# A change to a kernel

A Trainium2 kernel in raw Bass. Each change is traced through the code before it is run; then its result is given, and at the end why.

## The inputs

From the reference program:

~~~python
kernel_name = 'mk_vit_tower_d1_tok_img768_r4_8af5f6'
~~~

The reference program's inputs, by name, type and shape:

~~~text
x: float32 [32, 3, 96, 96]
L0_tok_proj_w: float32 [192, 768]
L0_tok_proj_b: float32 [192]
L0_attn_ww1: float32 [2304, 192]
L0_attn_ww2: float32 [192, 768]
L0_attn_bb2: float32 [192]
L0_attn_sx1: float32 []
L0_attn_zx1: float32 []
L0_attn_sw1: float32 []
L0_attn_zw1: float32 []
L0_attn_sq: float32 []
L0_attn_zq: float32 []
L0_attn_sk: float32 []
L0_attn_zk: float32 []
L0_attn_sa: float32 []
L0_attn_za: float32 []
L0_attn_sv: float32 []
L0_attn_zv: float32 []
L0_attn_sx2: float32 []
L0_attn_zx2: float32 []
L0_attn_sw2: float32 []
L0_attn_zw2: float32 []
L0_ffn_Wg: float32 [192, 4]
L0_ffn_bg: float32 [4]
L0_ffn_W1: float32 [4, 192, 768]
L0_ffn_b1: float32 [4, 768]
L0_ffn_W2: float32 [4, 768, 192]
L0_ffn_b2: float32 [4, 192]
~~~

## The kernel

This version passes the check below. Parts that the changes do not touch are left out, as marked.

~~~python
from contextlib import ExitStack
import concourse.bass as bass
from concourse import mybir
F32 = mybir.dt.float32
BF16 = mybir.dt.bfloat16
F16 = mybir.dt.float16
I16 = mybir.dt.int16
I32 = mybir.dt.int32
U32 = mybir.dt.uint32
ALU = mybir.AluOpType
ACT = mybir.ActivationFunctionType
AX = mybir.AxisListType
P = 128
ROUND = 1.5 * 2.0 ** 23
QMAX = 15.0
EPS = 1e-5
WSCALE = 64.0
YB = 4
NCONST = 3 + 4 + 3 + 4 + 12 + 1 + 12 + 4
X1, W1Q, QQ, KQ, AQ, VQ, X2, W2Q = range(8)
def vit_kernel(nc, patches_d, proj_w_d, proj_b_d, quant_d, ww1_d, ww2_d, bb2_d,
               gate_w_d, gate_b_d, w1_d, b1_d, w2_d, b2_d, out_d):
    _, TT, KE, _ = patches_d.shape
    T = TT * P
    E = proj_w_d.shape[2]
    EC = E // 2
    TAIL = E - P
    NTOK = 36
    IMGS = T // NTOK
    PAIRS = IMGS // 2
    HEADS, DH = 12, 64
    INNER = HEADS * DH
    HB = INNER // P
    _, NEXP, HM = b1_d.shape
    HID = HM * P
    CH = 288
    CI = CH // NTOK
    CHUNKS = T // CH
    PPC = PAIRS // CHUNKS
    HT = HEADS * NTOK
    TRI = 3
    TR = TRI * NTOK
    TRIS = HEADS // TRI
    G3 = HEADS // (2 * TRI)
    SG = 2 * TRIS
    SLOT_TILES = (T + NEXP * (P - 1)) // P
    SLOTS = (NEXP - 1) * T + SLOT_TILES * P
    BLANKS = 3
    EARLY_GATES = 3
    WAVES = [(0, 5), (5, 7), (7, TT)]
    IDX = 2 * E + TAIL
    ROW = IDX + 4
    HI, LO = 2 * E, 2 * E + 2 * P
    QG, VG = HB // 2, PPC
    with ExitStack() as ctx:
        def sb(name, shape, dt=F32):
            return ctx.enter_context(nc.sbuf_tensor(name, shape, dt))
        def sem(name):
            return ctx.enter_context(nc.semaphore(name))
        def psum(name, shape):
            return ctx.enter_context(nc.psum_tensor(name, shape, F32))
        lin_bank = [psum(f"lin_bank{i}", [P, 2, 512]) for i in range(2)]
        score_bank = psum("score_bank", [P, 512])
        probT_bank = psum("probT_bank", [P, 512])
        head_bank = psum("head_bank", [P, 2, 512])
        proj_bank = [score_bank[:, SG * NTOK:SG * NTOK + E]] * (TT - 1) + [lin_bank[0][:, 0, 0:E]]
        xnT_bank = [probT_bank[:, 256:512]] * (TT - 1) + [lin_bank[1][:, 0, 0:256]]
        emb_bank = [head_bank[:, 0], head_bank[:, 1], score_bank[:]]
        xqT_bank = probT_bank[0:EC].bitcast(BF16)[:, 0:2 * 3 * P].rearrange("p (c n) -> p c n", c=2)
        up_bank = [lin_bank[i // 2][:, i % 2] for i in range(4)]
        slotT_bank = [score_bank[:], probT_bank[:]]
        down_bank = [head_bank[:, 0], head_bank[:, 1]]
        count_bank = [lin_bank[0][:, half, 0:(TT + 1) * 4].rearrange("p (t e) -> p t e", e=4) for half in (1, 1, 0)]
        gate_early = score_bank[:, 480:480 + EARLY_GATES * 4].rearrange("p (t e) -> p t e", e=4)
        gate_late = lin_bank[1][:, 1, 0:TT * 4].rearrange("p (t e) -> p t e", e=4)
        patches = sb("patches", [P, TT, KE, P])
        proj_w = sb("proj_w", [P, KE, E])
        proj_b = sb("proj_b", [P, E])
        bb2 = sb("bb2", [P, E])
        quant = sb("quant", [P, 16])
        early = sb("early", [P, 6 * INNER])
        ww1 = early[0:EC].rearrange("p (c n) -> p c n", c=2)
        ww1q = sb("ww1q", [EC, 2, 3 * INNER], BF16)
        ww2 = sb("ww2", [P, HB, E])
        ww2q = sb("ww2q", [P, HB, E], BF16)
        inv = sb("inv", [P, 8])
        zr = sb("zr", [P, 8])
# ... lines 88 to 94 left out
        before = sb("before", [P, P], BF16)
# ... lines 96 to 111 left out
        QROW = G3 * CI * 4 * TR
# ... lines 113 to 117 left out
        VB = 2 * PPC - 1
# ... lines 119 to 131 left out
        gate_w = sb("gate_w", [EC, 2, NEXP])
        gate_b = sb("gate_b", [P, NEXP])
        prio = sb("prio", [P, NEXP])
        earlier = sb("earlier", [P, NEXP, NEXP])
        tile_no = sb("tile_no", [P, SLOT_TILES])
        logit = sb("logit", [P, TT, NEXP])
        isbest = sb("isbest", [P, TT, NEXP])
        best = sb("best", [P, TT])
# ... lines 140 to 176 left out
        slots_d = nc.dram_tensor("slots", (SLOTS, ROW), F32).ap()
        (quant_in, proj_in, bias_in, bb2_in, ww2_in, gate_in, b12_in, blank_out,
         scattered) = map(sem, (
             "quant_in", "proj_in", "bias_in", "bb2_in", "ww2_in", "gate_in", "b12_in",
             "blank_out", "scattered"))
        stored = [sem(f"stored{b}") for b in range(YB)]
        w1_in = [sem(f"w1_in{e}") for e in range(NEXP)]
        w2_in = [sem(f"w2_in{e}") for e in range(NEXP)]
        patch_in = [sem(f"patch_in{t}") for t in range(TT)]
        ww1_in = [sem(f"ww1_in{s}") for s in range(3)]
        xs_in = [sem(f"xs_in{j}") for j in range(SLOT_TILES)]
        pool_step, nought_ok, ident_ok, pad_ok, qpad_ok, blank_ok, const_ok, setup, scales_ok, psum_clear = map(sem, (
            "pool_step", "nought_ok", "ident_ok", "pad_ok", "qpad_ok", "blank_ok", "const_ok", "setup", "scales_ok", "psum_clear"))
        w_int, w_quant, emb_ps, h_ok, stat_ok, aggr_ok, var_ok, rstd_ok, rscale_ok, norm_ok, xq_ok = map(sem, (
            "w_int", "w_quant", "emb_ps", "h_ok", "stat_ok", "aggr_ok", "var_ok", "rstd_ok", "rscale_ok",
            "norm_ok", "xq_ok"))
        hb_ok, xqT_ps, xqT_ok = map(sem, ("hb_ok", "xqT_ps", "xqT_ok"))
        lin_ps, lin_int, q_ok, k_ok, v_ok = map(sem, ("lin_ps", "lin_int", "q_ok", "k_ok", "v_ok"))
        s_ps, mx_ok, dif_ok, ex_ok, den_ok, rden_ok, aint_ok, aq_ok = map(sem, (
            "s_ps", "mx_ok", "dif_ok", "ex_ok", "den_ok", "rden_ok", "aint_ok", "aq_ok"))
        aT_ps, aT_ok, o_ps, o_int, o_ok = map(sem, ("aT_ps", "aT_ok", "o_ps", "o_int", "o_ok"))
        pr_ps, h2_ok, xn_ok, xhi_ok, xlo_ok, xnT_ps, xnT_ok, gate_ps = map(sem, (
            "pr_ps", "h2_ok", "xn_ok", "xhi_ok", "xlo_ok", "xnT_ps", "xnT_ok", "gate_ps"))
        whi_ok, wlo_ok, route, onehot_ok, count_ps, logit_ok, slot_ok, slot_row_ok, expert_ok = map(sem, (
            "whi_ok", "wlo_ok", "route", "onehot_ok", "count_ps", "logit_ok", "slot_ok", "slot_row_ok", "expert_ok"))
        slotT_ps, slotT_ok, up_ps, g_ok, ghi_ok, glo_ok, down_ps, res_ok, y_ok = map(sem, (
            "slotT_ps", "slotT_ok", "up_ps", "g_ok", "ghi_ok", "glo_ok", "down_ps", "res_ok", "y_ok"))
        STEPS = PAIRS + 7
        def lin_groups(i):
            if i == -1:
                return [("q", 0, n) for n in range(QG)] + [("k", 0, n) for n in range(QG)]
            out = []
            c, r = divmod(i, PPC)
            if i < 2:
                out += [("v", 0, n) for n in range(i * VG // 2, (i + 1) * VG // 2)]
            if c + 1 < CHUNKS:
                if r == 0:
# ... lines 214 to 216 left out
                if r >= 2:
                    out += [("v", c + 1, n) for n in range((r - 2) * VG // 2, (r - 1) * VG // 2)]
            return out
        def tiles_at(i, delay):
            return [t for t in range(TT) if i - delay == 4 + min(2 * t, PAIRS - 2)]
        lin_no, lin_order = {}, []
        for i in range(-1, STEPS):
            for x in lin_groups(i):
                lin_no[x] = len(lin_order)
                lin_order.append(x)
        SPLITS = [(1, e, c) for e in range(NEXP) for c in range(2)] + [(2, e, c) for e in range(NEXP) for c in range(2)]
        EARLY, AHEAD = 2 * NEXP, 6
        def split_views(n):
            which, e, c = SPLITS[n]
            if which == 1:
                return w1f[:, e, c], w1[:, e, 2 * c], w1[:, e, 1 + c]
            ms = slice(c * HM // 2, (c + 1) * HM // 2)
            return w2f[:, e, ms], w2[:, e, ms, 0], w2[:, e, ms, 1]
        def splits_at(i):
            return [n for n in range(AHEAD, len(SPLITS)) if i == (1 + n - AHEAD if n < EARLY else 7 + n)]
        CHOOSE_AT, COUNT_AT, PLACE_AT = {17: 0, 20: 1}, {17: 0, 21: 1}, {18: 0, 21: 1}
        WCH = [(s, c) for s in range(3) for c in range(2)] + [(3, c) for c in range(2)]
        def weight_views(n):
            s, c = WCH[n]
            if s < 3:
                cols = slice(s * INNER, (s + 1) * INNER)
                return W1Q, ww1[:, c, cols], wint[0:EC, n % 2], ww1q[:, c, cols]
            ms = slice(c * HB // 2, (c + 1) * HB // 2)
            return W2Q, ww2[:, ms], wint[:, n % 2, 0:HB // 2 * E].rearrange("p (m n) -> p m n", n=E), ww2q[:, ms]
        def load_experts(engine):
            return nc.values_load_multi_w_load_instructions(expert[0:1, :], engines=[engine], min_val=0, max_val=NEXP - 1,
                                                            skip_runtime_bounds_check_because=(
                                                                "between one and all experts have started at a tile"))[1]
        def groups(x):
            return x.rearrange("p (h n) -> p h n", n=NTOK)
        block = ctx.enter_context(nc.Block())
        @block.sync
        def _(sp):
# ... lines 255 to 264 left out
            sp.dma_start(ww2[:], ww2_d).then_inc(ww2_in, 16)
            sp.dma_start(gate_w[:], gate_w_d).then_inc(gate_in, 16)
            sp.dma_start(gate_b[:], gate_b_d.partition_broadcast(P)).then_inc(gate_in, 16)
            for e in range(NEXP):
                sp.wait_ge(emb_ps, 2 * e + 2)
                sp.dma_start(w1f[:, e, 0], w1_d[0:P, e]).then_inc(w1_in[e], 16)
                for half in range(2):
                    sp.dma_start(w1f[half * TAIL:(half + 1) * TAIL, e, 1], w1_d[P:E, e]).then_inc(w1_in[e], 16)
            sp.dma_start(b1[:], b1_d).then_inc(b12_in, 16)
            sp.dma_start(b2[:], b2_d.rearrange("e n -> (e n)").partition_broadcast(P)).then_inc(b12_in, 16)
# ... lines 275 to 279 left out
            for e in range(NEXP):
                sp.wait_ge(wlo_ok, 2 * e + 2)
                sp.dma_start(w2f[:, e], w2_d[:, e]).then_inc(w2_in[e], 16)
            sp.wait_ge(wlo_ok, len(SPLITS))
            sp.wait_ge(slot_row_ok, 1)
            at = nc.values_load_multi_w_load_instructions(slot_row[0:1, :], engines=[mybir.EngineType.SP], min_val=0,
                                                          max_val=SLOTS - P, skip_runtime_bounds_check_because=(
# ... lines 287 to 291 left out
        def _(pool):
            gp = nc.gpsimd
            steps = [0]
            def step(ins):
                steps[0] += 1
                ins.then_inc(pool_step, 1)
                pool.wait_ge(pool_step, steps[0])
# ... lines 299 to 306 left out
            def add_bias(t):
                if t == 0:
                    pool.wait_ge(bb2_in, 16)
                pool.wait_ge(norm_ok, t + 1)
                gp.tensor_tensor(row[:, t, 0:E], row[:, t, 0:E], bb2[:], ALU.add).then_inc(hb_ok, 1)
            for t in range(TT):
                pool.wait_ge(var_ok, t + 1)
# ... lines 314 to 337 left out
            def scale(t):
                pool.wait_ge(var_ok, TT + t + 1)
                gp.tensor_tensor(rstd[:, t:t + 1], veps[:, t:t + 1], nhalf[:], ALU.pow).then_inc(rstd_ok, 1)
            def scatter(w, t0, t1):
                pool.wait_ge(blank_out, 16 * BLANKS)
                pool.wait_ge(const_ok, NCONST)
                pool.wait_ge(xlo_ok, t1)
                pool.wait_ge(xhi_ok, 2 * t1)
                pool.wait_ge(slot_ok, w + 1)
                for t in range(t0, t1):
                    gp.indirect_dma_start(out=slots_d, out_offset=bass.IndirectOffsetOnAxis(ap=slot[:, t:t + 1], axis=0),
                                          in_=row[:, t, :], in_offset=None,
                                          bounds_check=SLOTS - 1, oob_is_err=False).then_inc(scattered, 16)
            for t in range(TT):
                scale(t)
                if t == 6:
                    scatter(0, 0, 3)
            scatter(0, 3, 5)
            scatter(1, 5, 7)
            scatter(2, 7, TT)
            for j in range(SLOT_TILES):
                pool.wait_ge(y_ok, j + 1)
                gp.indirect_dma_start(out=out_d, out_offset=bass.IndirectOffsetOnAxis(
                                          ap=xs[:, j, IDX:IDX + 1].bitcast(I32), axis=0),
                                      in_=yo[:, j % YB, :], in_offset=None,
                                      bounds_check=T - 1, oob_is_err=False).then_inc(stored[j % YB], 16)
            for b in range(YB):
                pool.wait_ge(stored[b], 16 * (SLOT_TILES // YB))
        @block.scalar
        def _(act):
            a = nc.scalar
            def weights(n):
                s, w, wi, _ = weight_views(n)
                if WCH[n][0] < 3:
                    act.wait_ge(ww1_in[WCH[n][0]], 16)
                if n >= 2:
                    act.wait_ge(w_quant, n - 1)
                a.activation(wi, w, ACT.Copy, scale=inv[0:w.shape[0], s:s + 1]).then_inc(w_int, 1)
            def tokens_T(c):
                act.wait_ge(xqT_ps, c + 1)
                off = c * CH % P
                a.copy(xqT[:, :, c * CI:(c + 1) * CI, 0:NTOK],
                       xqT_bank[:, :, off:off + CH].rearrange("p c (i n) -> p c i n", n=NTOK)).then_inc(xqT_ok, 1)
            def linear(x):
                kind, c, n = x
                j = lin_no[x]
                bank = lin_bank[j % 2]
                act.wait_ge(lin_ps, j + 1)
                if kind == "v":
                    p = c * PPC + n
                    if p == 0:
                        act.wait_ge(w_quant, len(WCH))
                    if p >= 2:
                        act.wait_ge(v_ok, p - 1)
                    a.activation(vint[:, p % 2].rearrange("p (s n) -> p s n", s=2), bank[:, :, 0:INNER // 2],
                                 ACT.Copy, scale=rv).then_inc(lin_int, 1)
                    return
                if c >= 1 and n == 0:
                    act.wait_ge(q_ok if kind == "q" else k_ok, 2 * c if kind == "q" else c)
                if kind == "k":
                    a.activation(kint[:, 2 * n:2 * n + 2], bank[:, :, 0:CH], ACT.Copy, scale=rk).then_inc(lin_int, 1)
                    return
                a.activation(qint[:, :, :, n], bank[:, :, 0:CH].rearrange(
                                 "p g (i n) -> p g i n", n=NTOK), ACT.Copy, scale=rq).then_inc(lin_int, 1)
            def split_high(n):
                if n < EARLY:
                    act.wait_ge(w1_in[SPLITS[n][1]], 48)
                else:
                    act.wait_ge(w2_in[SPLITS[n][1]], 16)
                w, whi, _ = split_views(n)
                a.activation(whi, w, ACT.Copy, scale=WSCALE).then_inc(whi_ok, 1)
            act.wait_ge(nought_ok, 1)
            blocks = q[:].rearrange("p b n -> p (b n)").bitcast(F32)
# ... lines 411 to 427 left out
            weights(7)
            for n in range(AHEAD):
                split_high(n)
            for i in range(STEPS):
                if i < PAIRS:
                    b = i % 2
                    act.wait_ge(dif_ok, i + 1)
# ... lines 435 to 441 left out
                p = i - 2
                if 0 <= p < PAIRS:
                    act.wait_ge(o_ps, p + 1)
                    if p >= 4 and p % 2 == 0:
                        act.wait_ge(o_ok, p // 2 - 1)
                    dst = oint[:, p // 2 % 2, :, (p % 2) * 2 * NTOK:(p % 2 + 1) * 2 * NTOK]
# ... lines 448 to 456 left out
                p = i - 1
                if 0 <= p < PAIRS:
                    act.wait_ge(aT_ps, p + 1)
                    if p >= 2:
                        act.wait_ge(o_ps, p - 1)
                    a.copy(aT[:, p % 2], probT_bank[:, 0:HT // 2].bitcast(BF16)).then_inc(aT_ok, 1)
                for t in tiles_at(i, 3):
                    act.wait_ge(xnT_ps, t + 1)
                    if t >= 2:
                        act.wait_ge(gate_ps, t - 1)
                    a.copy(xnT[:, t % 2], xnT_bank[t][0:EC].rearrange(
                        "p (c n) -> p c n", c=2)).then_inc(xnT_ok, 1)
                for n in splits_at(i):
                    split_high(n)
            act.wait_ge(const_ok, 1)
            a.activation(warm[:], nhalf[0:1], ACT.Gelu)
            act.wait_ge(b12_in, 32)
            act.wait_ge(expert_ok, 1)
            experts = load_experts(mybir.EngineType.Activation)
            for j, e in enumerate(experts):
                for m in range(HM):
                    n = j * HM + m
                    act.wait_ge(up_ps, n + 1)
                    if j >= 2 and m == 0:
                        act.wait_ge(glo_ok, 2 * (j - 1))
                    a.activation(g[:, j % 2, m], up_bank[n % 4][:, 0:P], ACT.Gelu, scale=1.0 / WSCALE,
                                 bias=b1[:, bass.ds(e, 1), m]).then_inc(g_ok, 1)
        @block.vector
        def _(dve):
            d = nc.vector
            steps = [0]
            def step(ins):
                steps[0] += 1
                ins.then_inc(setup, 1)
                dve.wait_ge(setup, steps[0])
            def mul(out, x, y):
                step(d.tensor_tensor(out, x, y, ALU.mult))
# ... lines 494 to 496 left out
            step(d.reciprocal(inv[:], scl))
            step(d.tensor_scalar(zr[:], zero, ROUND, ROUND, ALU.add, ALU.subtract))
            step(d.tensor_scalar(lo[:], zr[:], -1.0, None, ALU.mult))
            step(d.tensor_scalar(hi[:], zr[:], -1.0, QMAX, ALU.mult, ALU.add))
            mul(sxw, scl[:, X1:X1 + 1], scl[:, W1Q:W1Q + 1])
            mul(rq, sxw, inv[:, QQ:QQ + 1])
# ... lines 503 to 510 left out
            def clip(out, x, s, n=P, base=0):
                return d.tensor_scalar(out, x, lo[base:base + n, s:s + 1], hi[base:base + n, s:s + 1],
                                       ALU.max, ALU.min)
            def weights(n):
                s, w, wi, wq = weight_views(n)
                dve.wait_ge(w_int, n + 1)
                clip(wq, wi, s, w.shape[0]).then_inc(w_quant, 1)
            def moments(t, n):
                d.bn_stats(stats[:, n % 2], row[:, t, 0:E]).then_inc(stat_ok, 1)
            def variance(t, n):
                dve.wait_ge(stat_ok, n + 1)
                d.bn_aggr(mv[:, t], stats[:, n % 2]).then_inc(aggr_ok, 1)
            def guard(t, n):
                dve.wait_ge(aggr_ok, n + 1)
                d.tensor_scalar(veps[:, t:t + 1], mv[:, t, 1:2], EPS, None, ALU.add).then_inc(var_ok, 1)
            def token_scale(t):
                dve.wait_ge(rstd_ok, t + 1)
                d.tensor_tensor(rscale[:, t:t + 1], rstd[:, t:t + 1], inv[:, X1:X1 + 1], ALU.mult).then_inc(rscale_ok, 1)
            def round_tokens(t):
                dve.wait_ge(rscale_ok, t + 1)
                d.tensor_scalar(xint[:, t % 2], row[:, t, 0:E], mv[:, t, 0:1], rscale[:, t:t + 1],
                                ALU.subtract, ALU.mult).then_inc(norm_ok, 1)
            def clip_tokens(t):
                dve.wait_ge(norm_ok, t + 1)
                clip(xq[:, t], xint[:, t % 2], X1).then_inc(xq_ok, 1)
            def linear(x):
# ... lines 537 to 547 left out
                elif kind == "k":
                    if c >= 2:
                        dve.wait_ge(s_ps, (c - 1) * PPC)
                    clip(k[:, c % 2], kint[:], KQ).then_inc(k_ok, 1)
                else:
                    p = c * PPC + n
                    if p >= VB:
                        dve.wait_ge(o_ps, p - VB + 1)
                    clip(v[:, p % VB], vint[:, p % 2], VQ).then_inc(v_ok, 1)
            def clips_of(i):
                return [x for x in lin_groups(i) if x[0] == "v" or x[2] == QG - 1]
            def split_low(n):
                w, whi, wlo = split_views(n)
                dve.wait_ge(whi_ok, n + 1)
                rows = slice(TAIL if SPLITS[n][0] == 1 and SPLITS[n][2] else 0, P)
                d.scalar_tensor_tensor(wlo[rows], w[rows], WSCALE, whi[rows], ALU.mult, ALU.subtract).then_inc(wlo_ok, 1)
            for t in range(TT):
                dve.wait_ge(emb_ps, t + 1)
                if t == 0:
                    dve.wait_ge(bias_in, 16)
                d.tensor_tensor(row[:, t, 0:E], emb_bank[t % 3][:, 0:E], proj_b[:], ALU.add).then_inc(h_ok, 1)
                if t >= 1:
                    token_scale(t - 1)
# ... lines 571 to 586 left out
            clip_tokens(TT - 1)
            for n in range(TT - 2, len(WCH)):
                weights(n)
            routed = [0]
            def rstep(ins):
                routed[0] += 1
                ins.then_inc(route, 1)
                dve.wait_ge(route, routed[0])
            def each_expert(x, n):
                return x.unsqueeze(2).to_broadcast([P, n, NEXP])
            def each_tile(x, n):
                return x.unsqueeze(1).to_broadcast([P, n, NEXP])
            def choose(w):
                t0, t1 = WAVES[w]
                n, ts = t1 - t0, slice(t0, t1)
                if w == 0:
                    dve.wait_ge(gate_in, 32)
                    dve.wait_ge(const_ok, NCONST)
                dve.wait_ge(gate_ps, t1)
                if w == 0:
                    rstep(d.tensor_tensor(logit[:, 0:EARLY_GATES], gate_early[:, 0:EARLY_GATES],
                                          each_tile(gate_b[:], EARLY_GATES), ALU.add))
                late_ts = slice(max(t0, EARLY_GATES), t1)
                d.tensor_tensor(logit[:, late_ts], gate_late[:, late_ts],
                                each_tile(gate_b[:], t1 - late_ts.start), ALU.add).then_inc(logit_ok, 1)
                dve.wait_ge(logit_ok, w + 1)
                rstep(d.tensor_reduce(best[:, ts], logit[:, ts], AX.X, ALU.max))
                rstep(d.tensor_tensor(isbest[:, ts], logit[:, ts], each_expert(best[:, ts], n), ALU.is_equal))
                rstep(d.tensor_tensor(logit[:, ts], isbest[:, ts], each_tile(prio[:], n), ALU.mult))
                rstep(d.tensor_reduce(best[:, ts], logit[:, ts], AX.X, ALU.max))
                d.tensor_tensor(onehot[:, ts], logit[:, ts], each_expert(best[:, ts], n), ALU.is_equal).then_inc(onehot_ok, 1)
            def place_wave(w):
                ts = slice(*WAVES[w])
                counts = count_bank[w]
                dve.wait_ge(onehot_ok, w + 1)
                dve.wait_ge(count_ps, w + 1)
                rstep(d.tensor_tensor(place[:, ts], counts[:, ts], onehot[:, ts], ALU.mult))
                rstep(d.tensor_reduce(slot_f[:, ts], place[:, ts], AX.X, ALU.add))
                d.tensor_copy(slot[:, ts], slot_f[:, ts]).then_inc(slot_ok, 1)
            for i in range(STEPS):
                new, old = i < PAIRS, 0 <= i - 1 < PAIRS
                b, p = i % 2, i - 1
                ob = p % 2
                for t in tiles_at(i, 1):
                    dve.wait_ge(pr_ps, t + 1)
                if new:
                    dve.wait_ge(s_ps, i + 1)
                    d.tensor_reduce(mx[0:TR, b], groups(score_bank[0:TR, 0:SG * NTOK]), AX.X, ALU.max).then_inc(mx_ok, 1)
                if old:
                    dve.wait_ge(ex_ok, p + 1)
                    d.tensor_reduce(den[0:TR, ob], groups(ex[0:TR, ob]), AX.X, ALU.add).then_inc(den_ok, 1)
                if new:
                    dve.wait_ge(mx_ok, i + 1)
                    if i >= 2:
                        dve.wait_ge(ex_ok, i - 1)
                    d.tensor_tensor(groups(dif[0:TR, b]), groups(score_bank[0:TR, 0:SG * NTOK]),
                                    mx[0:TR, b].unsqueeze(2).to_broadcast([TR, SG, NTOK]),
                                    ALU.subtract).then_inc(dif_ok, 1)
                for t in tiles_at(i, 1):
                    dve.wait_ge(hb_ok, t + 1)
                    d.scalar_tensor_tensor(row[:, t, 0:E], proj_bank[t], so, row[:, t, 0:E],
                                           ALU.mult, ALU.add).then_inc(h2_ok, 1)
                n = i - 4
                if n >= 0 and n % 2 == 0 and n // 2 < PAIRS // 2:
                    n //= 2
                    dve.wait_ge(o_int, 2 * n + 2)
                    clip(oT[:, :, n * 4 * NTOK:(n + 1) * 4 * NTOK], oint[:, n % 2], X2).then_inc(o_ok, 1)
                clipped = clips_of(i - 1) if i else []
                values = [x for x in clipped if x[0] == "v"]
                for x in values[:1]:
# ... lines 657 to 681 left out
                for x in clipped:
                    if x[0] != "v":
                        linear(x)
                for t in tiles_at(i, 1):
                    guard(t, TT + t)
                for t in tiles_at(i, 2):
                    dve.wait_ge(rstd_ok, TT + t + 1)
                    if t >= 2:
                        dve.wait_ge(xnT_ps, t - 1)
                        dve.wait_ge(xlo_ok, t - 1)
                    d.tensor_scalar(xn[:, t % 2], row[:, t, 0:E], mv[:, t, 0:1], rstd[:, t:t + 1],
                                    ALU.subtract, ALU.mult).then_inc(xn_ok, 1)
                if i < 2:
                    for n in range(i * AHEAD // 2, (i + 1) * AHEAD // 2):
                        split_low(n)
                for n in splits_at(i - 1):
                    split_low(n)
                if i in CHOOSE_AT:
                    choose(CHOOSE_AT[i])
                if i in PLACE_AT:
                    place_wave(PLACE_AT[i])
            for n in splits_at(STEPS - 1):
                split_low(n)
            LAST = len(WAVES) - 1
            choose(LAST)
            place_wave(LAST)
            rstep(d.tensor_scalar(ntile[:], count_bank[LAST][:, TT], 1.0 / P, (P - 1) / 2 / P, ALU.mult, ALU.add))
            rstep(d.tensor_tensor(prod[:], earlier[:], each_tile(ntile[:], NEXP), ALU.mult))
            rstep(d.tensor_reduce(first[:], prod[:], AX.X, ALU.add))
            rstep(d.tensor_tensor(started[:], each_expert(tile_no[:], SLOT_TILES), each_tile(first[:], SLOT_TILES),
                                  ALU.is_ge))
            rstep(d.tensor_reduce(expert_f[:], started[:], AX.X, ALU.add))
            rstep(d.tensor_tensor(start_of[:], started[:], each_tile(first[:], SLOT_TILES), ALU.mult))
            rstep(d.tensor_reduce(first_of[:], start_of[:], AX.X, ALU.max))
            rstep(d.scalar_tensor_tensor(at_row[:], expert_f[:], float(T), tile_row[:], ALU.mult, ALU.add))
            d.scalar_tensor_tensor(slot_row[:], first_of[:], -float(P), at_row[:], ALU.mult, ALU.add).then_inc(slot_row_ok, 1)
            d.tensor_scalar(expert[:], expert_f[:], -1.0, None, ALU.add).then_inc(expert_ok, 1)
            def slots_T(j):
                dve.wait_ge(slotT_ps, j + 1)
                if j >= 3:
                    dve.wait_ge(up_ps, (j - 2) * HM)
                bank = slotT_bank[j % 2][:, 0:2 * P].bitcast(F16)
                d.tensor_copy(xT[:, j % 3], bank.rearrange("p (s n) -> p s n", s=4)).then_inc(slotT_ok, 1)
            def finish(j):
                e = experts[j]
                d.tensor_tensor(hres[:, j % 2], xs[:, j, 0:E], b2[:, bass.ds(e, 1), :].rearrange("p e n -> p (e n)"),
                                ALU.add).then_inc(res_ok, 1)
                dve.wait_ge(res_ok, 2 * j + 1)
                dve.wait_ge(down_ps, j + 1)
                d.scalar_tensor_tensor(hres[:, j % 2], down_bank[j % 2][:, E:2 * E], 1.0 / WSCALE, hres[:, j % 2],
                                       ALU.mult, ALU.add).then_inc(res_ok, 1)
                dve.wait_ge(res_ok, 2 * j + 2)
                if j >= YB:
                    dve.wait_ge(stored[j % YB], 16 * (j // YB))
                d.scalar_tensor_tensor(yo[:, j % YB], down_bank[j % 2][:, 0:E], 1.0 / WSCALE, hres[:, j % 2],
                                       ALU.mult, ALU.add).then_inc(y_ok, 1)
            dve.wait_ge(expert_ok, 1)
            experts = load_experts(mybir.EngineType.DVE)
            dve.wait_ge(b12_in, 32)
            slots_T(0)
            slots_T(1)
            for j in range(SLOT_TILES):
                for half in range(2):
                    ms = slice(half * HM // 2, (half + 1) * HM // 2)
                    dve.wait_ge(g_ok, j * HM + ms.stop)
                    if j >= 2 and half == 0:
                        dve.wait_ge(down_ps, j - 1)
                    d.tensor_copy(gs[:, j % 2, 0, ms], g[:, j % 2, ms]).then_inc(ghi_ok, 1)
                    dve.wait_ge(ghi_ok, 2 * j + half + 1)
                    d.tensor_tensor(gs[:, j % 2, 1, ms], g[:, j % 2, ms], gs[:, j % 2, 0, ms],
                                    ALU.subtract).then_inc(glo_ok, 1)
# ... lines 753 to 758 left out
        def _(pe):
            mm = nc.tensor.matmul
            def embed(t):
                pe.wait_ge(patch_in[t], 16)
                if t >= 3:
                    pe.wait_ge(h_ok, t - 2)
                for kc in range(KE):
                    last = mm(emb_bank[t % 3][:, 0:E], patches[:, t, kc], proj_w[:, kc], start=kc == 0, stop=kc == KE - 1)
                last.then_inc(emb_ps, 1)
            def tokens_T(c):
                pe.wait_ge(xq_ok, c * CH // P + 3)
                if c >= 1:
                    pe.wait_ge(xqT_ok, c)
                for x in range(3):
                    t = c * CH // P + x
                    for h in range(2):
                        last = nc.tensor.transpose(xqT_bank[:, h, x * P:(x + 1) * P], xq[:, t, h * EC:(h + 1) * EC], identb[:])
                last.then_inc(xqT_ps, 1)
            def linear(x):
                kind, c, n = x
                j = lin_no[x]
                bank = lin_bank[j % 2]
                if j >= 2:
                    pe.wait_ge(lin_int, j - 1)
                if n == 0:
                    pe.wait_ge(xqT_ok, c + 1)
                    pe.wait_ge(w_quant, {"q": 2, "k": 4, "v": 6}[kind])
                for half in range(2):
                    for kc in range(2):
                        if kind == "v":
                            p, w0 = c * PPC + n, 2 * INNER + half * INNER // 2
                            last = mm(bank[:, half, 0:INNER // 2], xqT[:, kc, 2 * p:2 * p + 2, :].rearrange("p i n -> p (i n)"),
                                      ww1q[:, kc, w0:w0 + INNER // 2], start=kc == 0, stop=kc == 1)
                        else:
                            m = HB + 2 * n + half if kind == "k" else n + QG * half
                            last = mm(bank[:, half, 0:CH], ww1q[:, kc, m * P:(m + 1) * P],
                                      xqT[:, kc, c * CI:(c + 1) * CI, 0:NTOK], start=kc == 0, stop=kc == 1)
                last.then_inc(lin_ps, 1)
# ... lines 797 to 827 left out
            def attend(p):
# ... lines 829 to 832 left out
                for m in range(HB):
                    for hp in range(2):
                        for par in range(2):
                            rows = slice(64 * par, 64 * par + NTOK)
                            h = 2 * m + hp
                            last = mm(head_bank[DH * hp:DH * hp + DH, par, m * NTOK:(m + 1) * NTOK],
                                      v[rows, p % VB, h * DH:(h + 1) * DH],
                                      aT[rows, p % 2, h * NTOK:(h + 1) * NTOK], start=True, stop=True)
                last.then_inc(o_ps, 1)
            def project(t):
                if 1 <= t < TT - 1:
                    pe.wait_ge(h2_ok, t)
                if t == TT - 1:
                    pe.wait_ge(lin_int, len(lin_order))
                if t == TT - 2:
                    pe.wait_ge(logit_ok, 1)
                pe.wait_ge(dif_ok, min(5 + 2 * t, PAIRS))
                pe.wait_ge(o_ok, -(-(t + 1) * P // (4 * NTOK)))
                pe.wait_ge(w_quant, len(WCH))
                for m in range(HB):
                    last = mm(proj_bank[t], oT[:, m, t * P:(t + 1) * P], ww2q[:, m], start=m == 0,
                              stop=m == HB - 1)
                last.then_inc(pr_ps, 1)
            def norm_T(t):
                if 1 <= t < TT - 1:
                    pe.wait_ge(xnT_ok, t)
                pe.wait_ge(xn_ok, t + 1)
                for c in range(2):
                    last = nc.tensor.transpose(xnT_bank[t][0:EC, c * P:(c + 1) * P],
                                               xn[:, t % 2, c * EC:(c + 1) * EC], ident[:])
                last.then_inc(xnT_ps, 1)
            def gate(t):
                pe.wait_ge(xnT_ok, t + 1)
                pe.wait_ge(gate_in, 32)
                bank = gate_early if t < EARLY_GATES else gate_late
                for w, (t0, t1) in enumerate(WAVES):
                    if w and t0 <= t < t1:
                        pe.wait_ge(logit_ok, w)
                for c in range(2):
                    last = mm(bank[:, t], xnT[:, t % 2, c], gate_w[:, c],
                              start=c == 0, stop=c == 1)
                last.then_inc(gate_ps, 1)
            def count(w):
                t0, t1 = WAVES[w]
                end = t1 + (t1 == TT)
                pe.wait_ge(onehot_ok, w + 1)
                pe.wait_ge(const_ok, NCONST)
                pe.wait_ge(lin_int, len(lin_order))
                bank = count_bank[w]
                mm(bank[:, t0:end], before[:], onehot[:, t0:end], start=True, stop=False)
                for t in range(end - 1):
                    s = max(t0, t + 1)
                    mm(bank[:, s:end], ones[:], onehot[:, t:t + 1].to_broadcast([P, end - s, NEXP]), start=False, stop=False)
                mm(bank[:, t0:t1], ones[:],
                   region[:].unsqueeze(1).to_broadcast([P, t1 - t0, NEXP]), start=False, stop=True).then_inc(count_ps, 1)
            pe.wait_ge(proj_in, 16)
            pe.wait_ge(psum_clear, 1)
# ... lines 890 to 902 left out
            scores(0)
            for i in range(STEPS):
                if i + 1 < PAIRS:
                    pe.wait_ge(dif_ok, i + 1)
                    for t in tiles_at(i, 1):
                        pe.wait_ge(h2_ok, t + 1)
                    for t in tiles_at(i, 5):
                        if t < EARLY_GATES:
                            gate(t)
                    scores(i + 1)
# ... lines 913 to 917 left out
                for t in tiles_at(i, 0):
                    project(t)
                if 0 <= i - 2 < PAIRS:
                    attend(i - 2)
                for x in lin_groups(i)[1:]:
                    linear(x)
                for t in tiles_at(i, 3):
                    pe.wait_ge(aT_ok, min(i - 1, PAIRS))
                    norm_T(t)
                if 0 <= i - 1 < PAIRS:
                    probs_T(i - 1)
                for t in tiles_at(i, 4):
                    if t >= EARLY_GATES:
                        pe.wait_ge(lin_int, len(lin_order))
                        gate(t)
                if i in COUNT_AT:
                    count(COUNT_AT[i])
            count(len(WAVES) - 1)
            def pieces(x, j):
                return [x[:, j, HI:HI + P], x[:, j, LO:LO + P], x[:, j, HI + P:HI + 2 * P], x[:, j, LO + P:LO + 2 * P]]
            def slots_T(j):
                pe.wait_ge(xs_in[j], 16)
                if j >= 2:
                    pe.wait_ge(slotT_ok, j - 1)
                out = slotT_bank[j % 2][:, 0:2 * P].bitcast(F16).rearrange("p (s n) -> p s n", s=4)
                for s, x in enumerate(pieces(xs16, j)):
                    last = nc.tensor.transpose(out[:, s], x, identh[:])
                last.then_inc(slotT_ps, 1)
            PASSES = [(0, 0), (0, 1), (1, 0), (2, 2), (2, 3)]
            def up_weights(j, part, m):
                return w1[:, bass.ds(experts[j], 1), part, m * P:(m + 1) * P].rearrange("p e n -> p (e n)")
            def down_weights(j, m):
                return w2[:, bass.ds(experts[j], 1), m].rearrange("p e s n -> p (e s n)")
            def up_addresses(j, m):
                for part in range(3):
                    nc.tensor.lower_ap(up_weights(j, part, m), for_matmul_weights=True)
            def down_address(j, m):
                nc.tensor.lower_ap(down_weights(j, m))
            def up(j, m):
                n = j * HM + m
                if n >= 4:
                    pe.wait_ge(g_ok, n - 3)
                for x, (part, piece) in enumerate(PASSES):
                    last = mm(up_bank[n % 4][:, 0:P], up_weights(j, part, m), xT[:, j % 3, piece],
                              start=x == 0, stop=x == len(PASSES) - 1)
                last.then_inc(up_ps, 1)
            def down(j, m, following):
# ... lines 965 to 977 left out
                if m == HM - 1:
                    last.then_inc(down_ps, 1)
            pe.wait_ge(expert_ok, 1)
            experts = load_experts(mybir.EngineType.PE)
            pe.wait_ge(xnT_ok, TT)
            pe.wait_ge(h2_ok, TT)
            slots_T(0)
            slots_T(1)
            pe.wait_ge(wlo_ok, EARLY)
            for j in range(SLOT_TILES):
                pe.wait_ge(slotT_ok, j + 1)
                if j == 1:
                    pe.wait_ge(wlo_ok, len(SPLITS))
                for m in range(HM):
                    up(j, m)
# ... lines 993 to 1004 left out
_OUT = ((32, 36, 192), "float32")
def kernel(**inputs):
# ... lines 1007 to 1022 left out
    def rows(w, r):
        return w.reshape(w.shape[0] // r, r, w.shape[1]).transpose(1, 0, 2)
# ... lines 1025 to 1041 left out
    for name, arr in arrays.items():
        sent[f"in_{name}"] = np.ascontiguousarray(arr)
        args.append(nc.dram_tensor(f"in_{name}", arr.shape, mybir.dt.from_np(arr.dtype), kind="ExternalInput").ap())
    args.append(nc.dram_tensor("out_0", (tok, emb), F32, kind="ExternalOutput").ap())
# ... lines 1046 to 1049 left out
~~~

## The check

Each version is built for the chip and then run in the instruction-level simulator with its race detector on. The run must end, and the outputs must be finite and agree with the reference within bounds. A version can fail by a data race, a semaphore race, a deadlock, NaN or inf, wrong values, a read of memory that it has not written, or a refusal by the build. The simulator fills memory that was never written with NaN and refuses most reads of bytes that still belong to an earlier tile. The race detector takes semaphore waits and drains, with what follows from them, as order. Queue order serves between TensorE's matmuls and transposes, except in the row-tile case below; on another engine it does not order a compute instruction's write after an earlier compute instruction's read, whatever the distance. It also counts as data races, when nothing orders them, two engines on one PSUM bank and 32-partition quadrant, reads included; two matmuls from different row tiles of one tiling mode into one bank and quadrant; and two Pool instructions in which different Q7 cores both read or both write the same 16 partitions, the cores being counted from each operand's start partition. A wait on an engine's compute instruction covers its earlier compute instructions. Most reads of SBUF or PSUM bytes last written under another tensor's name are refused, padding included.

## Change 1, to the kernel above

~~~diff
--- before.py
+++ after.py
@@ -47,7 +47,7 @@
     SLOTS = (NEXP - 1) * T + SLOT_TILES * P
     BLANKS = 3
     EARLY_GATES = 3
-    WAVES = [(0, 5), (5, 7), (7, TT)]
+    WAVES = [(0, 4), (4, 7), (7, TT)]
     IDX = 2 * E + TAIL
     ROW = IDX + 4
     HI, LO = 2 * E, 2 * E + 2 * P
@@ -72,7 +72,7 @@
         down_bank = [head_bank[:, 0], head_bank[:, 1]]
         count_bank = [lin_bank[0][:, half, 0:(TT + 1) * 4].rearrange("p (t e) -> p t e", e=4) for half in (1, 1, 0)]
         gate_early = score_bank[:, 480:480 + EARLY_GATES * 4].rearrange("p (t e) -> p t e", e=4)
-        gate_late = lin_bank[1][:, 1, 0:TT * 4].rearrange("p (t e) -> p t e", e=4)
+        gate_late = [lin_bank[1][:, half, 0:TT * 4].rearrange("p (t e) -> p t e", e=4) for half in (1, 0, 1)]
         patches = sb("patches", [P, TT, KE, P])
         proj_w = sb("proj_w", [P, KE, E])
         proj_b = sb("proj_b", [P, E])
@@ -232,9 +232,9 @@
                 return w1f[:, e, c], w1[:, e, 2 * c], w1[:, e, 1 + c]
             ms = slice(c * HM // 2, (c + 1) * HM // 2)
             return w2f[:, e, ms], w2[:, e, ms, 0], w2[:, e, ms, 1]
-        def splits_at(i):
-            return [n for n in range(AHEAD, len(SPLITS)) if i == (1 + n - AHEAD if n < EARLY else 7 + n)]
-        CHOOSE_AT, COUNT_AT, PLACE_AT = {17: 0, 20: 1}, {17: 0, 21: 1}, {18: 0, 21: 1}
+        HIGH_AT = {6: 1, 7: 2, 8: 11, 9: 11, 10: 12, 11: 12, 12: 13, 13: 13, 14: 14, 15: 14}
+        LOW_AT = {0: 0, 1: 0, 2: 0, 3: 1, 4: 1, 5: 1, 6: 2, 7: 3, 8: 16, 9: 17, 10: 17, 11: 18, 12: 18, 13: 19, 14: 19, 15: 20}
+        CHOOSE_AT, COUNT_AT, PLACE_AT = {16: 0, 20: 1}, {16: 0, 21: 1}, {17: 0, 21: 1}
         WCH = [(s, c) for s in range(3) for c in range(2)] + [(3, c) for c in range(2)]
         def weight_views(n):
             s, c = WCH[n]
@@ -351,9 +351,8 @@
             for t in range(TT):
                 scale(t)
                 if t == 6:
-                    scatter(0, 0, 3)
-            scatter(0, 3, 5)
-            scatter(1, 5, 7)
+                    scatter(0, 0, 4)
+            scatter(1, 4, 7)
             scatter(2, 7, TT)
             for j in range(SLOT_TILES):
                 pool.wait_ge(y_ok, j + 1)
@@ -466,8 +465,9 @@
                         act.wait_ge(gate_ps, t - 1)
                     a.copy(xnT[:, t % 2], xnT_bank[t][0:EC].rearrange(
                         "p (c n) -> p c n", c=2)).then_inc(xnT_ok, 1)
-                for n in splits_at(i):
-                    split_high(n)
+                for n in HIGH_AT:
+                    if HIGH_AT[n] == i:
+                        split_high(n)
             act.wait_ge(const_ok, 1)
             a.activation(warm[:], nhalf[0:1], ACT.Gelu)
             act.wait_ge(b12_in, 32)
@@ -607,7 +607,7 @@
                     rstep(d.tensor_tensor(logit[:, 0:EARLY_GATES], gate_early[:, 0:EARLY_GATES],
                                           each_tile(gate_b[:], EARLY_GATES), ALU.add))
                 late_ts = slice(max(t0, EARLY_GATES), t1)
-                d.tensor_tensor(logit[:, late_ts], gate_late[:, late_ts],
+                d.tensor_tensor(logit[:, late_ts], gate_late[w][:, late_ts],
                                 each_tile(gate_b[:], t1 - late_ts.start), ALU.add).then_inc(logit_ok, 1)
                 dve.wait_ge(logit_ok, w + 1)
                 rstep(d.tensor_reduce(best[:, ts], logit[:, ts], AX.X, ALU.max))
@@ -691,17 +691,13 @@
                         dve.wait_ge(xlo_ok, t - 1)
                     d.tensor_scalar(xn[:, t % 2], row[:, t, 0:E], mv[:, t, 0:1], rstd[:, t:t + 1],
                                     ALU.subtract, ALU.mult).then_inc(xn_ok, 1)
-                if i < 2:
-                    for n in range(i * AHEAD // 2, (i + 1) * AHEAD // 2):
+                for n in LOW_AT:
+                    if LOW_AT[n] == i:
                         split_low(n)
-                for n in splits_at(i - 1):
-                    split_low(n)
                 if i in CHOOSE_AT:
                     choose(CHOOSE_AT[i])
                 if i in PLACE_AT:
                     place_wave(PLACE_AT[i])
-            for n in splits_at(STEPS - 1):
-                split_low(n)
             LAST = len(WAVES) - 1
             choose(LAST)
             place_wave(LAST)
@@ -856,6 +852,8 @@
             def norm_T(t):
                 if 1 <= t < TT - 1:
                     pe.wait_ge(xnT_ok, t)
+                if t == TT - 1:
+                    pe.wait_ge(logit_ok, 2)
                 pe.wait_ge(xn_ok, t + 1)
                 for c in range(2):
                     last = nc.tensor.transpose(xnT_bank[t][0:EC, c * P:(c + 1) * P],
@@ -864,10 +862,10 @@
             def gate(t):
                 pe.wait_ge(xnT_ok, t + 1)
                 pe.wait_ge(gate_in, 32)
-                bank = gate_early if t < EARLY_GATES else gate_late
-                for w, (t0, t1) in enumerate(WAVES):
-                    if w and t0 <= t < t1:
-                        pe.wait_ge(logit_ok, w)
+                w = [t0 <= t < t1 for t0, t1 in WAVES].index(True)
+                bank = gate_early if t < EARLY_GATES else gate_late[w]
+                if w == 2:
+                    pe.wait_ge(logit_ok, 1)
                 for c in range(2):
                     last = mm(bank[:, t], xnT[:, t % 2, c], gate_w[:, c],
                               start=c == 0, stop=c == 1)
~~~

### Trace

1. The hunks, in order.
 - `WAVES` becomes (0,4), (4,7), (7,9).
 - `gate_late` becomes a list over lin_bank[1] halves 1, 0, 1.
 - `splits_at` is replaced by `HIGH_AT` and `LOW_AT`. choose(0) and count(0) move from 17 to 16, and place_wave(0) from 18 to 17.
 - Pool scatters become (0,0,4), (1,4,7), (2,7,9).
 - ScalarE and VectorE split loops follow the new tables, and the trailing split loop goes.
 - `choose` reads `gate_late[w]`.
 - `norm_T(8)` gains a wait for logit_ok 2.
 - `gate` picks its bank by wave, and only wave 2 waits, for logit_ok 1.

2. Numbers. T = 32*36 = 1152, TT = 9, E = 192, PAIRS = 16, CHUNKS = 4, PPC = 4, STEPS = 23, NEXP = 4, and there are 16 splits. `4 + min(2 * t, PAIRS - 2)` gives bases 4, 6, 8, 10, 12, 14, 16, 18, 18 for t = 0..8. project(t) runs in PE trip base, norm_T at base+3, gates 0..2 at trips 9, 11, 13, and gates 3..8 at trips 14, 16, 18, 20, 22, 22.

3. Splits: do the counts still match the order? High runs 0..5 before the loop, then 6 at 1, 7 at 2, 8 and 9 at 11, and so on to 14 and 15 at 14. Low runs 0..2 at 0, 3..5 at 1, 6 at 2, 7 at 3, 8 at 16, up to 15 at 20. Both ascend, every index 0..15 appears once, and each low follows its high (`dve.wait_ge(whi_ok, n + 1)`). SP's w2f load waits wlo_ok 2e+2, at most 8, reached in VectorE trip 3, so high 8 at trip 11 can be fed. High writes into `w2` move from trips 15..22 to 11..14. The declaration of `w2` and any sharing of its bytes are left out, so nothing is concluded there.

4. Scatters: 4 + 3 + 2 = 9 DMAs. `scatter(0, 0, 4)` waits xlo_ok 4, xhi_ok 8 and slot_ok 1. slot_ok 1 comes from VectorE trip 17, which needs rstd only through tile 5 (tile 6's xn is at trip 18). scale(6) precedes the scatter anyway, and tile 7's xn is at trip 20. The Pool does not hold up its own condition. Closed.

5. Waves in `gate_late`. gate(3) writes lin_bank[1] half 1. Gates 4, 5, 6 write half 0, and gates 7, 8 write half 1 after logit_ok 1. choose(0) waits `gate_ps` 4, so gate(3) is complete. gate(4) in PE trip 16 may overlap choose(0), but it is in another 2 KiB bank. choose(1) waits gate_ps 7 and reads half 0; later gates go to half 1. choose(2) waits gate_ps 9. Were linears still in these banks? `lin_groups` ends at trip 11 (c <= 2) as its printed conditions show, and gates 3 and up wait `lin_int, len(lin_order)`. Closed.

6. `xnT_bank[8]` is lin_bank[1] half 0, columns 0:256, over wave 1's gates. norm_T(8) in PE trip 21 now waits logit_ok 2. Its producer is choose(1) in VectorE trip 20, which needs gate(6) from PE trip 20, before norm_T(8). VectorE trip 20's xn(7) and xn(8) need xnT_ps 6 and 7, with norm_T(6) at PE trip 19. There is no cycle, and the overwrite follows the read.

7. Counts. count(0) writes columns of tiles 0..3 of lin_bank[0] half 1, after onehot_ok 1 from choose(0). place_wave(0) at VectorE 17 waits count_ps 1. count(1) uses the same bank with start=True, but waits onehot_ok 2, later on VectorE than place_wave(0). The clear touches bits, not data, as the Trainium skill's PSUM page states, and the old wave is already read. count(2) uses half 0 after choose(2), and project(8)'s result there was read at VectorE 19. Closed.

8. The first tensor read of choose(0) is `gate_early[:, 0:EARLY_GATES]`, columns 480:492 of score_bank. Who writes that bank around trip 16? `proj_bank` for t = 0..7 is `score_bank[:, SG * NTOK:SG * NTOK + E]`, that is columns 288:480 of the same 2 KiB bank on all 128 partitions. Formerly choose(0) sat in VectorE trip 17, after `dve.wait_ge(pr_ps, t + 1)` with tiles_at(17,1) = tile 6, so project(6) was complete. project(7) then waited logit_ok 1. The read was fenced on both sides.

9. Now it sits in VectorE trip 16. tiles_at(16,1) asks for base 15 and is empty, so there is no pr_ps wait there. The last such wait was pr_ps 6 at trip 15. project(6) runs in PE trip 16, with these waits, besides w_quant 8, which VectorE raises before its loop:
 - h2_ok 6, met in VectorE trip 15;
 - dif_ok min(17,16) = 16, met in VectorE trip 15;
 - o_ok ceil(896/144) = 7, met by VectorE trip 16's clip, n = 6.
 The `if t == TT - 2` logit wait is for project(7) only. Thus project(6) becomes free in VectorE trip 16 before choose(0), and nothing makes it wait for the gate read.

10. Does something in VectorE trip 16 wait for PE work after project(6)?
 - The o_int wait is for 14, from pairs 12 and 13, whose attends end in PE trip 15.
 - ex_ok 16 comes before those matmuls.
 - xn(5) needs rstd_ok 15, xnT_ps 4 and xlo_ok 4, all from earlier trips.
 - split_low(8) needs whi_ok 9, from ScalarE trip 11.
 - choose(0) waits gate_ps 4, met by gate(3) in PE trip 14, before project(6).
 Lines 657 to 681 are left out. They could order the two only by a wait for pr_ps 7 or by a chain through attend(14), probs_T(15) or later PE work. The attention operands of pair 15 must themselves be ready before probs_T(15), so no visible need for such a chain exists.

11. The reverse order is also absent: logit_ok 1 and onehot_ok 1 are first awaited by PE in count(0), at the end of trip 16, after project(6) is issued. So project(6)'s six matmuls and VectorE's read of columns 480:492 meet on one bank and all quadrants, unordered. The columns differ, but the Trainium skill's PSUM page says a different address in the same bank and quadrant still collides, and the check counts it as a race. The `gate_early` values themselves are not overwritten, so this is a bank conflict, not lost data.

12. Ranking. First comes the unordered pair of project(6) against choose(0)'s `gate_early` read on score_bank. It follows from the printed waits, subject to the left-out lines of VectorE trip 16. Second, and unproven, is earlier writing of `w2` over bytes whose sharing is not printed. No deadlock or wrong count was found. The expected outcome is a data race in the form of a PSUM bank conflict.

Verdict before the run: it fails with a data race (chance of passing: 17 in 100).

### Result

The version failed with a data race.

~~~text
PsumBankConflict: PSUM bank conflict (core 0): DVE READ(score_bank) and the earlier PE WRITE(score_bank) both use PSUM bank 4, partitions 0-31, and nothing orders them: the earlier instruction is PE instruction #1010 and engine DVE is only synchronized with PE instructions through #994.
Prior Instruction I-3669 :  PE Matmult out=[dt.float32@score_bank_set+288:[[512, 128], [1, 192]]] in=[dt.bfloat16@ww2q_set+960:[[1152, 128], [1, 192]], dt.bfloat16@oT_set+6528:[[6912, 128], [1, 128]]] start_tensor_calc=False stop_tensor_calc=True tile_size=(128, 128) tile_position=(0, 0)  update:S[pr_ps]++1
Current Instruction I-1944 : DVE TensorTensor wait:S[gate_ps]>=4 out=[dt.float32@logit_set:[[36, 128], [1, 12]]] in=[dt.float32@score_bank_set+480:[[512, 128], [1, 12]], dt.float32@gate_b_set:[[4, 128], [0, 3], [1, 4]]] op=AluOpType.add  update:S[route]++1
~~~

## Trying a fix

Step 9 already found this fault. PE #1010, the last `project(6)` matmul into score_bank+288, is unordered with the DVE read at +480, whose wait for `gate_ps` 4 reaches only #994. The repair must hold project(6) behind `logit_ok` 1; project(7) follows it in PE order.

~~~diff
--- before.py
+++ after.py
@@ -841,5 +841,5 @@
                 if t == TT - 1:
                     pe.wait_ge(lin_int, len(lin_order))
-                if t == TT - 2:
+                if t == TT - 3:
                     pe.wait_ge(logit_ok, 1)
                 pe.wait_ge(dif_ok, min(5 + 2 * t, PAIRS))
~~~

The `logit_ok` increment follows choose(0)'s `gate_early` read, so projects 6 and 7 both write after it. The new risk is a deadlock: attend(14) and probs_T(15) now stand behind choose(0). The printed VectorE trip 16 needs neither, and a left-out wait on them is unlikely. The other gate and count banks appear fenced; a later hidden fault remains possible, so passing is likely but not certain. Chance of passing: 85 in 100.

The patched version passed the check.

The pass confirms that project(6) behind `logit_ok` 1 removes the race without a deadlock in the simulator; the patched version was not run on a chip. It cures the fault; project(7) follows in queue order. It gives up project(6)'s overlap with choose(0) up to the sum that raises `logit_ok`, and puts attend(14) and probs_T(15) behind that sum. "Must hold project(6) behind `logit_ok` 1" is too strong: a read before trip 16's clip, which gives o_ok 7, would also do. "Unlikely" was a guess at left-out lines. That the wait for `gate_ps` 4 "reaches only #994" is false: it reaches gate(3) in PE trip 14, and attend(13)'s 24 matmuls lie between gate(3) and project(6), so gate(3) comes before #994. The message's #994 is the last PE instruction that VectorE is synchronized with through any of its waits.

## Why change 1 failed

The deciding rule is the check's, also in the Trainium skill's PSUM page: two engines may not use one bank and quadrant at once, even at disjoint columns. Before the change, pr_ps 7 in VectorE trip 17 put project(6) ahead of the read, and project(7)'s wait for logit_ok 1 kept the next write behind it. A chip would be harmed where the accesses overlap: PSUM_COLLISION, status 1004 and wrong read data (not run).

The trace in hindsight. Steps 8 to 11 decided it.

Step 11 is false in part: "logit_ok 1 and onehot_ok 1 are first awaited by PE in count(0)". count(0) in trip 16 waits for onehot_ok 1 only; in the failing version logit_ok 1 is first awaited by project(7) in PE trip 18. The finding stands, since both waits follow project(6).

Step 10 rested partly on left-out VectorE lines. The message settles that doubt: it finds nothing that orders the read after project(6). Step 3's `w2` doubt lies in split tables that the patched version keeps; its pass clears them in the simulator only.

To carry over. When a PSUM read is moved to another loop trip, list each other engine's accesses, reads included, to the same bank and quadrants, not just to its columns. Check that each is ordered, directly or through a chain of waits: either the read comes after it, by a wait at or before the read on its engine, or it waits for the read or for a later compute instruction or drain of that engine.
